# A change to a kernel

A Trainium2 kernel in raw Bass. Each change is traced through the code before it is run; then its result is given, and at the end why.

## The inputs

From the reference program:

~~~python
kernel_name = 'mk_seq_preln_d1_jaxref_r4_f6ece6'
~~~

The reference program's inputs, by name, type and shape:

~~~text
L0_attn_x: float32 [2, 2048, 256]
L0_attn_W1q: float32 [256, 256]
L0_attn_b1q: float32 [256]
L0_attn_W2q: float32 [256, 256]
L0_attn_b2q: float32 [256]
L0_attn_W1k: float32 [256, 256]
L0_attn_b1k: float32 [256]
L0_attn_W2k: float32 [256, 256]
L0_attn_b2k: float32 [256]
L0_attn_W1v: float32 [256, 256]
L0_attn_b1v: float32 [256]
L0_attn_W2v: float32 [256, 256]
L0_attn_b2v: float32 [256]
L0_attn_ln_w: float32 [256]
L0_attn_ln_b: float32 [256]
L0_ffn_tile_sigs: float32 [8, 32]
L0_ffn_W: float32 [8, 256, 256]
L0_ffn_b: float32 [8, 256]
~~~

## The kernel

This version passes the check below. Parts that the changes do not touch are left out, as marked.

~~~python
from contextlib import ExitStack
import concourse.bass as bass
from concourse import mybir
F32 = mybir.dt.float32
F32R = mybir.dt.float32r
I32 = mybir.dt.int32
ALU = mybir.AluOpType
ACT = mybir.ActivationFunctionType
AX_X = mybir.AxisListType.X
P = 128
NB = 2
T = 2048
C = 256
KC = C // P
GT = 512
CH = GT // P
STEPS = NB * T // GT
NT = 8
DP = 32
LOW = 32
EPS = 1e-5
INV_SCALE = float((C * 512) ** -0.5)
NJ = T // P
ROW = C + 2
NPAIR = NJ + NT - 1
FILLS = 16
WARM = (24, 6)
# ... lines 28 to 33 stand in the diff
    rows_sbp = scratch.rearrange("(g c p) (b d) -> g b p c d", p=P, c=CH, b=NB)
    x_gbp = x.rearrange("b (g c p) d -> g b p c d", p=P, c=CH)
    out_rows = out.rearrange("b s d -> (b s) d")
    with ExitStack() as ctx:
        def sb(name, shape, dt=F32):
            return ctx.enter_context(nc.sbuf_tensor(name, shape, dt))
        def sem(name):
            return ctx.enter_context(nc.semaphore(name))
        w_stage = sb("w_stage", [P, 6, KC, C])
        w_all = sb("w_all", [P, NT, 2, KC * C], F32R)
        w_sp = w_all[:, 0:6].rearrange("p m a (k c) -> p m a k c", k=KC)
        wf_sp = w_all
        b_cols = sb("b_cols", [P, 5, KC])
# ... lines 47 to 55 left out
        xres = [sb(f"xres{b}", [P, CH, ROW]) for b in range(NB)]
        xn = sb("xn", [P, CH, C])
        st1 = sb("st1", [P, CH, 6])
# ... lines 59 to 65 stand in the diff
        k32 = sb("k32", [P, KC, GT])
        v32 = sb("v32", [P, CH, C])
        sc32 = sb("sc32", [P, GT])
# ... lines 69 to 78 left out
        sc_ps = ctx.enter_context(nc.psum_tensor("sc_ps", [P, 512], F32))
# ... lines 80 to 87 left out
        bias_in = sem("bias_in")
# ... lines 89 to 95 left out
        var1 = sem("var1")
        rstd1 = sem("rstd1")
        xn_done = sem("xn_done")
        res_done = sem("res_done")
        fill = sem("fill")
# ... lines 101 to 110 left out
        k_lo = sem("k_lo")
        v_sum = sem("v_sum")
        v_hi = sem("v_hi")
        v_lo = sem("v_lo")
# ... lines 115 to 120 left out
        o_ready = sem("o_ready")
# ... lines 122 to 133 left out
        rstd3 = sem("rstd3")
        shift3 = sem("shift3")
        x1_out = [sem(f"x1_out{b}") for b in range(NB)]
# ... lines 137 to 144 stand in the diff
        carved = [0]
        def carve(*dims, parts=P):
            n, at = 1, carved[0]
# ... lines 148 to 151 left out
            return w_flat[0:parts, at:at + n].rearrange(f"p ({' '.join(names)}) -> p {' '.join(names)}",
                                                        **dict(zip(names, dims)))
# ... lines 154 to 189 left out
        rest = sb("rest", [P, NJ])
        lane = sb("lane", [P, P])
        lane_p = sb("lane_p", [P, 1])
        lane_oh = [(xn if j < CH * KC else v32)[:, j // KC % CH, j % KC * P:j % KC * P + P] for j in range(NJ)]
        idx_i = sb("idx_i", [P, NB, NJ], I32)
        x_stage = [xt[i][:, :, :].rearrange("p (t k) c -> p t k c", t=2) for i in range(2)]
        h_stage = h_flat[:, 0:4 * KC * C].rearrange("p (t k c) -> p t k c", t=4, k=KC)
# ... lines 197 to 199 left out
        t_bank = ring + [s_ps[0]]
        y_bank = o_ps + [sc_ps, s_ps[1]]
        attention = ExitStack()
# ... lines 203 to 209 stand in the diff
        scT = sb_a("scT", [P, 2, GT], F32R)
        state = [sb_a(f"state{b}", [P, 2, KC * C], F32R) for b in range(NB)]
        attention.close()
# ... lines 213 to 215 left out
        rv = sem("rv")
        lanes = sem("lanes")
        rp = sem("rp")
# ... lines 219 to 221 left out
        got = [sem(f"got{i}") for i in range(RB)]
        sent = sem("sent")
        rows_in = sem("rows_in")
# ... lines 225 to 233 stand in the diff
        y_ps = sem("y_ps")
        y_done = sem("y_done")
        gate_dve = sem("gate_dve")
# ... lines 237 to 252 left out
        def _(sp):
            def load_x(g, b):
                sp.dma_start(xt[b][:, :, :], x_gbp[bass.ds(g, 1), b].rearrange("g p c d -> p (g c) d")
                             ).then_inc(x_in[b], 16)
            def store(g, b):
                sp.wait_ge(shift3, NB * g + b + 1)
                sp.dma_start(rows_sbp[bass.ds(g, 1), b].rearrange("g p c d -> p (g c) d"), xres[b][:, :, :]
                             ).then_inc(x1_out[b], 16)
            load_x(0, 0)
            for i, w in enumerate((w1[Q], w1[K], w1[V], w2[Q], w2[K], w2[V])):
                sp.dma_start(w_stage[:, i, :, :], w.rearrange("(k p) n -> p k n", p=P)).then_inc(w_in[i], 16)
                if i == 2:
                    load_x(0, 1)
# ... lines 266 to 273 stand in the diff
                    sp.wait_ge(res_done, NB * g + b + 2)
                    load_x(g + 1 + b, 1 - b)
                store(g, b)
            with sp.Fori(0, STEPS // NB - 2) as g:
                for b in range(NB):
                    body(g, b, True, True)
            body(STEPS // NB - 2, 0, True, True)
            body(STEPS // NB - 2, 1, True, False)
            ffn_v = ffn_w.rearrange("t (k p) d -> p t k d", p=P)
            sp.wait_ge(xn_done, STEPS)
            sp.wait_ge(res_done, STEPS)
            for i in range(2):
                sp.dma_start(x_stage[i], ffn_v[:, 2 * i:2 * i + 2]).then_inc(ffn_in[i], 16)
# ... lines 287 to 292 stand in the diff
                sp.dma_start(rows_sbp[STEPS // NB - 1, NB - 1, :, cs, :], xres[NB - 1][:, cs, :]
                             ).then_inc(x1_out[NB - 1], 16)
            def copy_block(n, p):
                sp.wait_ge(rows_in, n + 1)
                sp.dma_start(acc[:, bass.ds(n, 1), :].rearrange("p k (b d) -> p (k b) d", b=NB),
                             rows[:, bass.ds(n, 1), :].rearrange("p k (b d) -> p (k b) d", b=NB)[:, :, 0:C]
                             ).then_inc(copy_in[p], 16)
            def block_there(turn, p):
                sp.wait_ge(copy_in[p], 16 * turn + 16)
                sp.sem_inc(copied, 1)
            copy_block(0, 0)
            with sp.Fori(0, NJ // 2 - 1) as i:
# ... lines 305 to 311 left out
            sp.sem_inc(copied, NPAIR - NJ)
        @block.tensor
        def _(te):
# ... lines 315 to 323 left out
            def front_transposes(s, first):
                te.wait_ge(xn_done, s + 1)
                for k in range(KC):
# ... lines 327 to 330 left out
                    last.then_inc(fill, 1)
            def front_h(s, ms, first):
                for m in ms:
# ... lines 334 to 337 left out
                    for k in range(KC):
                        if m == 0:
                            te.wait_ge(xnT_lo, 2 * s + 1 + k)
                        last = mm3(ring[(2 + m) % 3][:, :], [wpair(m // 2, k, m % 2 * P, m % 2 * P + P)],
                                   [[xnT[:, a, k, :] for a in range(2)]], start=k == 0, stop=k == KC - 1)
                    last.then_inc(fill, 1)
            def front_qk(s, which, first):
# ... lines 345 to 348 left out
                for j in (2 * which, 2 * which + 1):
# ... lines 350 to 353 left out
                    mm3(ring[(8 + j) % 3][:, :], [wpair(3 + which, k, j % 2 * P, j % 2 * P + P) for k in range(KC)],
                        [[hT[:, 2 * which + k, a, :] for a in range(2)] for k in range(KC)]).then_inc(fill, 1)
            def front_v(s, first):
# ... lines 357 to 360 left out
                for j in range(2):
# ... lines 362 to 365 left out
                    for c in (2 * j, 2 * j + 1):
                        last = mm3(ring[j][:, c % 2 * C:c % 2 * C + C],
                                   [[hT[:, 4 + k, a, cols(c)] for a in range(2)] for k in range(KC)],
                                   [wpair(5, k, 0, C) for k in range(KC)])
                    last.then_inc(fill, 1)
            def front_scores(b, s, first):
                te.wait_ge(q_lo, 2 * s + 2)
                te.wait_ge(k_lo, 2 * s + 2)
                if not first:
                    te.wait_ge(sc_mask, s)
                for c in range(CH):
                    last = mm3(sc_ps[:, cols(c)], [[kT[:, a, k, cols(c)] for a in range(2)] for k in range(KC)],
                               [[qT[b][:, a, k, cols(c)] for a in range(2)] for k in range(KC)])
                last.then_inc(scores, 1)
            def front_ktok(s):
                for n in range(2):
# ... lines 382 to 385 left out
                    for i in range(4):
                        last = te.transpose(ring[(14 + n) % 3][:, cols(i)], k32[:, i % 2, cols(2 * n + i // 2)],
                                            ident[:, :])
                    last.then_inc(fill, 1)
            def back_chunk(b, s, c):
# ... lines 391 to 393 left out
                mm3(o, [[qT[b][:, a, k, cols(c)] for a in range(2)] for k in range(KC)],
                    [[state[b][:, a, k * C:k * C + C] for a in range(2)] for k in range(KC)], stop=False)
                if c == 0:
                    te.wait_ge(v_lo, 2 * s + 2)
                    te.wait_ge(ktok_lo, 2 * s + 2)
                vs = [vtok[b][:, a, c, :] for a in range(2)]
                for k in range(KC):
# ... lines 401 to 405 left out
                mm3(o, [[scT[:, a, cols(c)] for a in range(2)]], [vs], start=False).then_inc(o_ready, 1)
            def body(g, b, front, lead, fillers=None):
                s = NB * g + b
                if front:
                    front_transposes(s + 1, False)
                back_chunk(b, s, 0)
                for c in range(1, CH):
                    if front:
                        front_h(s + 1, (2 * c - 2, 2 * c - 1), False)
                    elif fillers:
                        fillers(c - 1)
                    back_chunk(b, s, c)
                if front:
                    front_qk(s + 1, 0, False)
                    front_qk(s + 1, 1, False)
                    front_v(s + 1, False)
                    front_ktok(s + 1)
                    front_scores(1 - b, s + 1, False)
            def route_scores():
                te.wait_ge(rv, 3)
                te.wait_ge(table_in, 16)
                for j in range(NJ):
                    last = te.matmul(sc_ps[:, j * NT:j * NT + NT], peT[:, cols(j)], sgn_r[:, :],
                                     start=True, stop=True)
                last.then_inc(rp, 1)
            def route_counts():
                te.wait_ge(rv, 9)
                te.wait_ge(rconst, 5)
                oh = onehot[:, :, :].rearrange("p t j -> p (t j)")
                te.matmul(sc_ps[:, 128:256], lower[:, :], oh, start=True, stop=True)
                te.matmul(sc_ps[:, 256:384], ones[:, :], oh, start=True, stop=True).then_inc(rp, 1)
            def route_invert():
                te.wait_ge(rv, 23)
                te.wait_ge(sc_mask, STEPS)
                for j in range(NJ):
                    te.wait_ge(lanes, j + 1)
                    last = te.matmul(sc_ps[:, 0:NJ], lane_oh[j], poscol[:, j, :], start=(j == 0),
                                     stop=(j == NJ - 1))
                last.then_inc(rp, 1)
# ... lines 445 to 458 left out
            te.wait_ge(rv, 10)
            front_scores(0, 0, True)
            with te.Fori(0, STEPS // NB - 1) as g:
                for b in range(NB):
                    body(g, b, True, True)
            body(STEPS // NB - 1, 0, True, False)
            def tile_weights(t):
                te.wait_ge(ffn_in[min(t // 2, 2)], 16)
                if t < 3:
                    te.wait_ge(ktok_lo, 2 * STEPS)
                else:
                    te.wait_ge(wf_lo, t - 2)
                for k in range(KC):
                    for o in range(KC):
                        last = te.transpose(ring[t % 3][:, k * C + o * P:k * C + o * P + P],
# ... lines 474 to 483 stand in the diff
                    te.wait_ge(xb_lo, n - RB + 1)
                for b in range(NB):
                    for k in range(KC):
# ... lines 487 to 489 left out
            def block_products(n, p, first):
                t = te.value_load(pair_i[0:1, 0, bass.ds(n, 1)], min_val=0, max_val=NT - 1)
                te.wait_ge(xb_lo, n + 1)
                if not first:
# ... lines 494 to 508 stand in the diff
            def one_slot(turn, j, edge):
                n = RB * turn + j
                if not edge or n < NPAIR:
# ... lines 512 to 516 left out
        def _(act):
            act.dma_start(sig_in[:, :], sigs2).then_inc(sigs_in, 16)
            act.dma_start(b_cols[:, :, :].rearrange("p a k -> p (a k)"), bias_cols).then_inc(small_in, 16)
            act.dma_start(row_stage[:, :, :], rows3.partition_broadcast(P)).then_inc(small_in, 16)
            act.wait_ge(consts, 3)
            nc.scalar.activation(warm[:, :], half[:, 0:1], ACT.Gelu)
            def xnT_rounded(s):
                for k in range(KC):
                    act.wait_ge(fill, FILLS * s + 1 + k)
                    nc.scalar.copy(xnT[:, 0, k, :], ring[k][:, :]).then_inc(xnT_hi, 1)
            def gelus(s, ms):
                for m in ms:
                    act.wait_ge(fill, FILLS * s + 3 + m)
                    nc.scalar.activation(h32[:, m, :], ring[(2 + m) % 3][:, :], ACT.Gelu,
                                         bias=b1c[:, m // 2, m % 2:m % 2 + 1]).then_inc(gelu, 1)
            def h_rounded(s, m):
                act.wait_ge(gelu, 6 * s + m + 1)
                nc.scalar.copy(hT[:, m, 0, :], h32[:, m, :]).then_inc(h_hi, 1)
            def q_rounded(b, s):
                for j in range(2):
                    act.wait_ge(fill, FILLS * s + 9 + j)
                    nc.scalar.activation(qT[b][:, 0, j, :], ring[(8 + j) % 3][:, :], ACT.Identity,
                                         bias=b2c[:, Q, j:j + 1]).then_inc(q_hi, 1)
            def k_rounded(s):
                for j in range(2):
                    act.wait_ge(fill, FILLS * s + 11 + j)
                    nc.scalar.activation(k32[:, j, :], ring[(10 + j) % 3][:, :], ACT.Identity,
                                         bias=b2c[:, K, j:j + 1]).then_inc(k_full, 1)
                    act.wait_ge(k_full, 2 * s + 1 + j)
                    nc.scalar.copy(kT[:, 0, j, :], k32[:, j, :]).then_inc(k_hi, 1)
            def v_rounded(b, s):
                for j in range(2):
                    act.wait_ge(v_sum, 2 * s + 1 + j)
                    nc.scalar.copy(vtok[b][:, 0, 2 * j:2 * j + 2, :], v32[:, 2 * j:2 * j + 2, :]).then_inc(v_hi, 1)
            def scores_rounded(s):
                act.wait_ge(sc_mask, s + 1)
                nc.scalar.copy(scT[:, 0, :], sc32[:, :]).then_inc(sc_hi, 1)
            def ktok_rounded(b, s):
                for n in range(2):
                    act.wait_ge(fill, FILLS * s + 15 + n)
                    nc.scalar.copy(ktok[b][:, 0, 2 * n:2 * n + 2, :],
                                   ring[(14 + n) % 3][:, :].rearrange("p (c d) -> p c d", c=2)
                                   ).then_inc(ktok_hi, 1)
            def state_rounded(b, s, c):
                act.wait_ge(s_ready, 4 * s + c + 1)
                nc.scalar.copy(state[b][:, 0, :], s_ps[b][:, :]).then_inc(s_hi, 1)
            def tile_rounded(ts):
                for t in ts:
                    act.wait_ge(wf_t, t + 1)
                    nc.scalar.copy(wf_sp[:, t, 0, :], ring[t % 3][:, :]).then_inc(wf_hi, 1)
            def body(g, b, front, lead, fillers=None):
                s = NB * g + b
                if front:
                    xnT_rounded(s + 1)
                state_rounded(b, s, 0)
                for c in range(1, CH):
                    if front:
                        for m in (2 * c - 2, 2 * c - 1):
                            gelus(s + 1, (m,))
                            h_rounded(s + 1, m)
                    elif fillers:
                        fillers(c - 1)
                    if front or c < CH - 1:
                        state_rounded(b, s, c)
                if front:
                    q_rounded(1 - b, s + 1)
                    k_rounded(s + 1)
                    v_rounded(1 - b, s + 1)
                    ktok_rounded(1 - b, s + 1)
                    scores_rounded(s + 1)
            for i in range(6):
# ... lines 588 to 592 left out
                nc.scalar.copy(w_sp[:, i, 0, :, :], w_stage[:, i, :, :]).then_inc(w_hi, 1)
# ... lines 594 to 596 left out
            act.wait_ge(rp, 1)
# ... lines 598 to 604 left out
            scores_rounded(0)
            with act.Fori(0, STEPS // NB - 1) as g:
                for b in range(NB):
# ... lines 608 to 615 stand in the diff
                act.wait_ge(rows_in, n + 1)
                if not first:
                    act.wait_ge(xb_t, n - RB + 1)
                for b in range(NB):
                    r = rows[:, bass.ds(k, 1), b * ROW:(b + 1) * ROW].rearrange("p k d -> p (k d)")
                    last = nc.scalar.activation(xnb[p][:, b, :], r[:, 0:C], ACT.Identity, bias=r[:, C:C + 1],
                                                scale=r[:, C + 1:C + 2])
                last.then_inc(xnb_done, 1)
# ... lines 624 to 633 stand in the diff
            block_norm(0, 1, True)
            def one_slot(turn, j, edge):
                n = RB * turn + j
# ... lines 637 to 642 left out
        def _(dve):
# ... lines 644 to 647 left out
            def lead_var(g, b):
# ... lines 649 to 655 left out
                nc.vector.tensor_scalar(ve1[:, :], mv1[:, :, 1], EPS, None, ALU.add).then_inc(var1, 1)
            def lead_norm(g, b, first):
                s = NB * g + b
                dve.wait_ge(rstd1, s + 1)
                if not first:
                    dve.wait_ge(fill, FILLS * (s - 1) + 2)
                for c in range(CH):
                    last = nc.vector.tensor_scalar(xn[:, c, :], xt[b][:, c, :], mv1[:, c, 0:1], rs1[:, c:c + 1],
                                                   ALU.subtract, ALU.mult)
                last.then_inc(xn_done, 1)
            def xnT_rest(s):
                for k in range(KC):
                    dve.wait_ge(xnT_hi, 2 * s + 1 + k)
                    nc.vector.tensor_tensor(xnT[:, 1, k, :], ring[k][:, :], xnT[:, 0, k, :].bitcast(F32),
                                            ALU.subtract).then_inc(xnT_lo, 1)
            def h_rest(s, m):
                dve.wait_ge(h_hi, 6 * s + m + 1)
                nc.vector.tensor_tensor(hT[:, m, 1, :], h32[:, m, :], hT[:, m, 0, :].bitcast(F32),
                                        ALU.subtract).then_inc(h_lo_dve, 1)
            def q_rest(b, s):
                for j in range(2):
                    dve.wait_ge(q_hi, 2 * s + 1 + j)
                    nc.vector.scalar_tensor_tensor(out=qT[b][:, 1, j, :], in0=ring[(8 + j) % 3][:, :],
                                                   scalar=b2c[:, Q, j:j + 1], in1=qT[b][:, 0, j, :].bitcast(F32),
                                                   op0=ALU.add, op1=ALU.subtract).then_inc(q_lo, 1)
            def k_rest(s):
                for j in range(2):
                    dve.wait_ge(k_hi, 2 * s + 1 + j)
                    nc.vector.tensor_tensor(kT[:, 1, j, :], k32[:, j, :], kT[:, 0, j, :].bitcast(F32),
                                            ALU.subtract).then_inc(k_lo, 1)
            def ktok_rest(b, s):
                for n in range(2):
                    dve.wait_ge(ktok_hi, 2 * s + 1 + n)
                    nc.vector.tensor_tensor(ktok[b][:, 1, 2 * n:2 * n + 2, :],
                                            ring[(14 + n) % 3][:, :].rearrange("p (c d) -> p c d", c=2),
                                            ktok[b][:, 0, 2 * n:2 * n + 2, :].bitcast(F32),
                                            ALU.subtract).then_inc(ktok_lo, 1)
            def v_biased(s, j):
                dve.wait_ge(fill, FILLS * s + 13 + j)
                nc.vector.tensor_tensor(v32[:, 2 * j:2 * j + 2, :], ring[j][:, :].rearrange("p (c d) -> p c d", c=2),
                                        b2v_row[:, :].unsqueeze(1).broadcast_to([P, 2, C]),
                                        ALU.add).then_inc(v_sum, 1)
            def scores_masked(s):
                dve.wait_ge(scores, s + 1)
                nc.vector.tensor_tensor(sc32[:, :].rearrange("p (c i) -> p c i", c=CH),
                                        sc_ps[:, :].rearrange("p (c i) -> p c i", c=CH),
                                        tril[:, :].unsqueeze(1).broadcast_to([P, CH, P]), ALU.mult).then_inc(sc_mask, 1)
            def scores_rest(s):
                dve.wait_ge(sc_hi, s + 1)
                nc.vector.tensor_tensor(scT[:, 1, :], sc32[:, :], scT[:, 0, :].bitcast(F32),
                                        ALU.subtract).then_inc(sc_lo, 1)
            def state_rest(b, s, c):
                dve.wait_ge(s_hi, 4 * s + c + 1)
                nc.vector.tensor_tensor(state[b][:, 1, :], s_ps[b][:, :], state[b][:, 0, :].bitcast(F32),
                                        ALU.subtract).then_inc(s_lo, 1)
            def out_centred(s, c):
                o = o_ps[c % 2][:, 0:C]
                dve.wait_ge(o_ready, 4 * s + c + 1)
                nc.vector.bn_stats(st2[:, c, :], o).then_inc(o_stat, 1)
                dve.wait_ge(o_stat, 4 * s + c + 1)
                alone(dve, gate_dve)
                nc.vector.bn_aggr(mv2[:, c, :], st2[:, c, :]).then_inc(o_aggr, 1)
                dve.wait_ge(o_aggr, 4 * s + c + 1)
                nc.vector.scalar_tensor_tensor(out=cen[:, c, :], in0=o, scalar=mv2[:, c, 0:1], in1=lnw_row[:, :],
                                               op0=ALU.subtract, op1=ALU.mult).then_inc(o_cen, 1)
            def out_var(cs=slice(0, CH)):
                nc.vector.tensor_scalar(ve2[:, cs], mv2[:, cs, 1], EPS, None, ALU.add).then_inc(var2, 1)
            def x1_final(g, b, cs, part=0):
                s = NB * g + b
                if cs[0] == 0 or part:
                    dve.wait_ge(rstd2, s + 1 + part)
                    dve.wait_ge(res_done, s + 1)
                for c in cs:
                    nc.vector.scalar_tensor_tensor(out=xres[b][:, c, 0:C], in0=cen[:, c, :],
                                                   scalar=rs2[:, c:c + 1], in1=xres[b][:, c, 0:C],
                                                   op0=ALU.mult, op1=ALU.add).then_inc(x1_made, 1)
# ... lines 732 to 736 left out
            def x1_var(g, b, cs=range(CH), part=0):
                s = NB * g + b + part
# ... lines 739 to 746 left out
                nc.vector.tensor_scalar(ve3[:, cs], mv3[:, cs, 1], EPS, None, ALU.add).then_inc(var3, 1)
            def body(g, b, front, lead, fillers=None):
                s = NB * g + b
                for c in range(1, CH - 1):
                    state_rest(b, s, c)
                    out_centred(s, c)
                    if fillers:
                        fillers(c - 1)
                    if lead and c == 1:
                        for i in range(CH):
                            lead_stat(g + 1, b, i)
                        lead_var(g + 1, b)
                    if lead and c == 2:
                        lead_norm(g + 1, b, False)
                    if front:
                        h_rest(s + 1, 2 * c - 2)
                out_centred(s, CH - 1)
                out_var()
                if front:
                    h_rest(s + 1, 4)
                    q_rest(1 - b, s + 1)
                state_rest(b, s, CH - 1)
                x1_final(g, b, (0, 1))
                if front:
                    k_rest(s + 1)
                    v_biased(s + 1, 0)
                    v_biased(s + 1, 1)
                    ktok_rest(1 - b, s + 1)
                    scores_masked(s + 1)
                x1_final(g, b, (2,))
                if front:
                    scores_rest(s + 1)
                if lead:
                    xnT_rest(s + 2)
                if front:
# ... lines 782 to 791 stand in the diff
                ins.then_inc(rv, 1)
                dve.wait_ge(rv, done[0])
            def tile_rest(ts):
                for t in ts:
                    dve.wait_ge(wf_hi, t + 1)
                    nc.vector.tensor_tensor(wf_sp[:, t, 1, :], ring[t % 3][:, :], wf_sp[:, t, 0, :].bitcast(F32),
                                            ALU.subtract).then_inc(wf_lo, 1)
# ... lines 799 to 804 left out
            def route_signs():
# ... lines 806 to 808 left out
                link(nc.vector.tensor_tensor(sgn_r[:, :], sgn[:, 0, :], sgn[:, 1, :], ALU.subtract))
            def route_argmax():
                dve.wait_ge(rp, 1)
                dve.wait_ge(rconst, 7)
                link(nc.vector.tensor_copy(rsc[:, :, :], sc_ps[:, 0:NJ * NT].rearrange("p (j t) -> p t j", t=NT)))
# ... lines 814 to 817 left out
                link(nc.vector.tensor_tensor(onehot[:, :, :], revt[:, :, :], over_t(rbest[:, :]), ALU.is_equal))
            def route_ranks():
                dve.wait_ge(rp, 2)
                link(nc.vector.tensor_copy(ranks[:, :, :, :].rearrange("p a t j -> p (a t j)"), sc_ps[:, 128:384]))
            def route_starts():
                tot = ranks[:, 1]
                link(nc.vector.tensor_tensor_scan(incl[:, :, :].rearrange("p t j -> p (t j)"),
                                                  keep[:, :, :].rearrange("p t j -> p (t j)"),
                                                  tot.rearrange("p t j -> p (t j)"), 0.0,
                                                  ALU.mult, ALU.add))
                link(nc.vector.tensor_tensor_scan(ends, keep8[:, :], incl[:, :, NJ - 1], 0.0, ALU.mult, ALU.add))
                link(nc.vector.tensor_tensor(starts, ends, incl[:, :, NJ - 1], ALU.subtract))
                link(nc.vector.tensor_tensor(zed[:, :, :], incl[:, :, :], tot, ALU.subtract))
                link(nc.vector.tensor_tensor(zed[:, :, :], zed[:, :, :], over_j(starts), ALU.add))
                link(nc.vector.tensor_tensor(zed[:, :, :], ranks[:, 0], zed[:, :, :], ALU.add))
            def route_slots():
                link(nc.vector.tensor_tensor(slot_t[:, :, :], zed[:, :, :], onehot[:, :, :], ALU.mult))
                link(nc.vector.tensor_reduce(slot[:, :], by_j(slot_t[:, :, :]), AX_X, ALU.add))
                dve.wait_ge(rconst, 8)
                link(nc.vector.tensor_tensor(above[:, :, :], slot[:, :].unsqueeze(2).broadcast_to([P, NJ, NJ + 1]),
                                             edges[:, :, :], ALU.is_ge))
# ... lines 839 to 849 stand in the diff
                link(nc.vector.tensor_tensor(blk_gt[:, :, :], over_j(starts), blk_edge[:, :, :], ALU.is_ge))
                link(nc.vector.tensor_reduce(blk_first, blk_gt[:, :, :], AX_X, ALU.add))
                link(nc.vector.scalar_tensor_tensor(out=pairs8, in0=blk_end, scalar=1.0, in1=blk_first,
                                                    op0=ALU.add, op1=ALU.subtract))
                link(nc.vector.tensor_tensor_scan(upto8, keep8[:, :], pairs8, 0.0, ALU.mult, ALU.add))
                link(nc.vector.tensor_tensor(before8, upto8, pairs8, ALU.subtract))
                link(nc.vector.scalar_tensor_tensor(out=base8, in0=blk_first, scalar=-1.0, in1=before8,
                                                    op0=ALU.add, op1=ALU.subtract))
            def route_pair_values():
# ... lines 859 to 861 left out
                link(nc.vector.tensor_tensor(pair_t[:, :, :], pge[:, 0], pge[:, 1], ALU.subtract))
# ... lines 863 to 866 left out
                link(nc.vector.tensor_reduce(pair_q[:, :, :], pair_m[:, :, :, :], AX_X, ALU.add))
            def route_tables():
                link(nc.vector.tensor_tensor(pair_f[:, 0], pair_q[:, 2], pcol[:, :, 0], ALU.add))
                link(nc.vector.tensor_scalar(pair_f[:, 1], pair_f[:, 0], float(NJ - 1), None, ALU.min))
                link(nc.vector.tensor_scalar(pair_f[:, 2], pair_f[:, 1], float(P), lane_p[:, :], ALU.mult, ALU.add))
                link(nc.vector.tensor_tensor(pair_f[:, 3], pair_f[:, 2], pair_q[:, 0], ALU.is_ge))
                link(nc.vector.tensor_tensor(pair_f[:, 4], pair_f[:, 2], pair_q[:, 1], ALU.is_ge))
# ... lines 874 to 883 stand in the diff
                last = nc.vector.memset(state[b][:, :, :].bitcast(F32), 0.0)
            last.then_inc(s_lo, 1)
            dve.sem_inc(o_cen, 2)
# ... lines 887 to 891 left out
            def weights_rest(ws):
                for i in ws:
                    dve.wait_ge(w_hi, i + 1)
                    nc.vector.tensor_tensor(w_sp[:, i, 1, :, :], w_stage[:, i, :, :],
                                            w_sp[:, i, 0, :, :].bitcast(F32), ALU.subtract).then_inc(w_lo, 1)
# ... lines 897 to 924 left out
            state_rest(0, 0, 0)
            out_centred(0, 0)
            with dve.Fori(0, STEPS // NB - 1) as g:
# ... lines 928 to 946 stand in the diff
            x1_stats(g, b, range(CH - 1))
            x1_var(g, b, range(CH - 1))
# ... lines 949 to 955 stand in the diff
                                        ALU.subtract).then_inc(xb_lo, 1)
            def block_out(n, p, first):
                k = dve.value_load(pair_i[0:1, 1, bass.ds(n, 1)], min_val=0, max_val=NJ - 1)
                dve.wait_ge(copied, n + 1)
                if not first:
                    dve.wait_ge(y_done, n)
                dve.wait_ge(y_ps, n + 1)
# ... lines 963 to 971 stand in the diff
                    block_rest(n, j)
                if not edge or n > 0:
                    block_out(n - 1, (j - 1) % RB, edge and n == 1)
            over_slots(dve, one_slot)
        @block.gpsimd
        def _(pool):
# ... lines 978 to 980 left out
            nc.gpsimd.affine_select(out=ident[:, :], in_=ident[:, :], compare_op=ALU.not_equal, fill=1.0, base=0,
# ... lines 982 to 988 left out
            def residual(g, b, first):
# ... lines 990 to 992 left out
                nc.gpsimd.tensor_tensor(xres[b][:, :, 0:C], xt[b][:, :, :],
                                        lnb_row[:, :].unsqueeze(1).broadcast_to([P, CH, C]),
                                        ALU.add).then_inc(res_done, 1)
            def h_rest(s, m):
                pool.wait_ge(h_hi, 6 * s + m + 1)
                nc.gpsimd.tensor_tensor(hT[:, m, 1, :], h32[:, m, :], hT[:, m, 0, :].bitcast(F32),
                                        ALU.subtract).then_inc(h_lo_pool, 1)
            def v_rest(b, s):
                for j in range(2):
                    pool.wait_ge(v_hi, 2 * s + 1 + j)
                    nc.gpsimd.tensor_tensor(vtok[b][:, 1, 2 * j:2 * j + 2, :], v32[:, 2 * j:2 * j + 2, :],
                                            vtok[b][:, 0, 2 * j:2 * j + 2, :].bitcast(F32),
                                            ALU.subtract).then_inc(v_lo, 1)
# ... lines 1006 to 1008 left out
            def rstd_x1(b, s, cs=slice(0, CH)):
                pool.wait_ge(var3, s + 1)
                nc.gpsimd.tensor_tensor(xres[b][:, cs, C + 1], ve3[:, cs], half[:, cs], ALU.pow).then_inc(rstd3, 1)
# ... lines 1012 to 1018 stand in the diff
                if front:
                    h_rest(s + 1, 1)
                    residual(g + b, 1 - b, False)
# ... lines 1022 to 1029 stand in the diff
            nc.gpsimd.affine_select(out=tril[:, :], in_=tril[:, :], compare_op=ALU.is_ge, fill=0.0, base=0,
                                    pattern=[[1, P]], channel_multiplier=-1).then_inc(consts, 1)
            nc.gpsimd.memset(ones[:, :], 1.0).then_inc(rconst, 1)
            nc.gpsimd.memset(keep8[:, :], 1.0)
# ... lines 1034 to 1036 left out
            nc.gpsimd.affine_select(out=lower[:, :], in_=ones[:, :], compare_op=ALU.is_gt, fill=0.0, base=0,
# ... lines 1038 to 1042 left out
            nc.gpsimd.iota(lane[:, :], [[1, P]], base=0, channel_multiplier=0, **exact)
# ... lines 1044 to 1050 left out
            nc.gpsimd.iota(pcol[:, :, :], [[1, NPAIR], [0, NT]], base=0, channel_multiplier=0, **exact
                           ).then_inc(rconst, 1)
            rstd_lead(1)
            pool.sem_inc(x1_out[1], 16)
# ... lines 1055 to 1078 stand in the diff
                if n >= RB:
                    pool.wait_ge(got[n % RB], 16 * (n // RB))
                    pool.sem_inc(rows_in, 1)
                if n < NJ:
                    pool.indirect_dma_start(out=rows[:, n, :], out_offset=None, in_=scratch,
                                            in_offset=bass.IndirectOffsetOnAxis(ap=idx_i[:, 0, n:n + 1], axis=0)
                                            ).then_inc(got[n % RB], 16)
            pool.sem_inc(rows_in, NPAIR - NJ)
            for n in range(NJ):
                pool.wait_ge(y_done, n + NPAIR - NJ + 1)
                for b in range(NB):
                    pool.indirect_dma_start(out=out_rows, out_offset=bass.IndirectOffsetOnAxis(
                                                ap=idx_i[:, b, n:n + 1], axis=0),
                                            in_=acc[:, n, b * C:(b + 1) * C], in_offset=None).then_inc(sent, 16)
            pool.wait_ge(sent, 16 * NB * NJ)
def position_table(seq, dim):
# ... lines 1095 to 1102 left out
    bits = np.ascontiguousarray(table.T).view(np.uint32)
    hi = ((bits + np.uint32(0x800)) & np.uint32(0xFFFFF000)).view(np.float32)
    return np.concatenate([hi, table.T - hi])
# ... lines 1106 to 1108 left out
def kernel(**inputs):
# ... lines 1110 to 1115 left out
    col = lambda name: x[name].reshape(KC, P).T
    arrays = {
# ... lines 1118 to 1121 left out
        "tile_sigs": _np.concatenate([x['L0_ffn_tile_sigs'].T] * 2),
        "tile_w": x['L0_ffn_W'],
        "tile_b": x['L0_ffn_b'],
        "position_table": position_table(T, DP),
# ... lines 1126 to 1129 left out
    out = nc.dram_tensor("out_0_dram", (NB, T, C), F32, kind="ExternalOutput").ap()
# ... lines 1131 to 1134 left out
~~~

## The check

Each version is built for the chip and then run in the instruction-level simulator with its race detector on. The run must end, and the outputs must be finite and agree with the reference within bounds. A version can fail by a data race, a semaphore race, a deadlock, NaN or inf, wrong values, a read of memory that it has not written, or a refusal by the build. The simulator fills memory that was never written with NaN and refuses most reads of bytes that still belong to an earlier tile. The race detector takes semaphore waits and drains, with what follows from them, as order. Queue order serves between TensorE's matmuls and transposes, except in the row-tile case below; on another engine it does not order a compute instruction's write after an earlier compute instruction's read, whatever the distance. It also counts as data races, when nothing orders them, two engines on one PSUM bank and 32-partition quadrant, reads included; two matmuls from different row tiles of one tiling mode into one bank and quadrant; and two Pool instructions in which different Q7 cores both read or both write the same 16 partitions, the cores being counted from each operand's start partition. A wait on an engine's compute instruction covers its earlier compute instructions. Most reads of SBUF or PSUM bytes last written under another tensor's name are refused, padding included.

## Change 1, to the kernel above

~~~diff
--- before.py
+++ after.py
@@ -28,6 +28,7 @@
 SPLIT = ((0, 0), (0, 1), (1, 0))
 Q, K, V = range(3)
 RB = 4
+ROWS_ROUTED = 25
 ROUTED = 46
 def mk_seq_kernel(nc, x, w1, w2, bias_cols, rows3, sigs2, ffn_w, ffn_b, pe, out):
     scratch = nc.dram_tensor("x1_rows", [T, NB * ROW], F32, kind="Internal").ap()
@@ -59,7 +60,6 @@
         mv1 = sb("mv1", [P, CH, 2])
         ve1 = sb("ve1", [P, CH])
         rs1 = sb("rs1", [P, CH])
-        qT0 = sb("qT0", [P, 2, KC, GT], F32R)
         h32 = sb("h32", [P, 6, GT])
         hT = sb("hT", [P, 6, 2, GT], F32R)
         peT = hT[0:2 * DP, 0:2].rearrange("p m a n -> p (m a n)")
@@ -137,8 +137,8 @@
         sgn = sb("sgn", [2 * DP, 2, NT])
         sgn_r = sb("sgn_r", [2 * DP, NT], F32R)
         sig_in = sb("sig_in", [2 * DP, NT])
-        bias_raw = sb("bias_raw", [LOW + 1, NT * C])
-        bias_hl = qT0[0:LOW + 1, :, :, :].rearrange("p a k n -> p (a k n)")
+        bias_raw = [k32[0:LOW + 1, :, :].rearrange("p k n -> p (k n)"), h32[0:LOW + 1, 4:6, :].rearrange("p m n -> p (m n)")]
+        bias_hl = sb("bias_hl", [LOW + 1, 2, NT * C // 2], F32R)
         ones_r = sb("ones_r", [LOW + 1, P], F32R)
         h_flat = h32[:, :, :].rearrange("p m n -> p (m n)")
         w_flat = w_stage[:, :, :, :].rearrange("p a k c -> p (a k c)")
@@ -203,7 +203,7 @@
         def sb_a(name, shape, dt):
             return attention.enter_context(nc.sbuf_tensor(name, shape, dt))
         xnT = sb_a("xnT", [P, 2, KC, GT], F32R)
-        qT = [qT0, sb_a("qT1", [P, 2, KC, GT], F32R)]
+        qT = [sb_a(f"qT{b}", [P, 2, KC, GT], F32R) for b in range(NB)]
         kT = sb_a("kT", [P, 2, KC, GT], F32R)
         ktok = [sb_a(f"ktok{b}", [P, 2, CH, C], F32R) for b in range(NB)]
         vtok = [sb_a(f"vtok{b}", [P, 2, CH, C], F32R) for b in range(NB)]
@@ -225,9 +225,9 @@
         xnb_done = sem("xnb_done")
         copy_in = [sem(f"copy_in{i}") for i in range(2)]
         copied = sem("copied")
-        bias_zero = sem("bias_zero")
         bias_hi = sem("bias_hi")
         bias_lo = sem("bias_lo")
+        ones_set = sem("ones_set")
         xb_t = sem("xb_t")
         xb_hi = sem("xb_hi")
         xb_lo = sem("xb_lo")
@@ -266,8 +266,6 @@
             sp.wait_ge(xn_done, 1)
             sp.wait_ge(res_done, 1)
             load_x(1, 0)
-            for at in (0, LOW):
-                sp.dma_start(bias_raw[at:at + 1, :], ffn_b.rearrange("(a t) d -> a (t d)", a=1)).then_inc(bias_in, 16)
             def body(g, b, front, lead):
                 if lead:
                     sp.wait_ge(xn_done, NB * g + b + 2)
@@ -287,6 +285,11 @@
             sp.wait_ge(h_lo_dve, 3 * STEPS)
             sp.wait_ge(h_lo_pool, 3 * STEPS)
             sp.dma_start(h_stage, ffn_v[:, 4:8]).then_inc(ffn_in[2], 16)
+            sp.wait_ge(k_lo, 2 * STEPS)
+            sp.wait_ge(fill, FILLS * STEPS)
+            for i in range(2):
+                sp.dma_start(bias_raw[i], ffn_b.rearrange("(i t) d -> i (t d)", i=2)[i].partition_broadcast(LOW + 1)
+                             ).then_inc(bias_in, 16)
             body(STEPS // NB - 1, 0, True, False)
             for part, cs in enumerate((slice(0, CH - 1), slice(CH - 1, CH))):
                 sp.wait_ge(shift3, STEPS + part)
@@ -474,10 +477,14 @@
                                             ffn_stage[t][:, o, cols(k)], ident[:, :])
                 last.then_inc(wf_t, 1)
             def fillers(n):
-                for t in range(3 * n, min(3 * n + 3, NT)):
-                    tile_weights(t)
+                if n == 0:
+                    for t in range(3):
+                        tile_weights(t)
+                if n == 1:
+                    route_invert()
             body(STEPS // NB - 1, 1, False, False, fillers)
-            route_invert()
+            for t in range(3, NT):
+                tile_weights(t)
             def block_transposes(n, p, first):
                 te.wait_ge(xnb_done, n + 1)
                 if not first:
@@ -494,15 +501,15 @@
                     te.wait_ge(y_done, n - RB + 1)
                 for b in range(NB):
                     te.matmul(y_bank[p][:, b * C:b * C + C], ones_r[:, :],
-                              bias_hl[:, bass.ds(t * C, C)], start=True, stop=False)
+                              bias_hl[:, :, :].rearrange("p i n -> p (i n)")[:, bass.ds(t * C, C)], start=True, stop=False)
                     last = mm3(y_bank[p][:, b * C:b * C + C],
                                [[xbT[p][:, a, b * C + k * P:b * C + k * P + P] for a in range(2)] for k in range(KC)],
                                [[wf_sp[:, bass.ds(t, 1), a, k * C:k * C + C].rearrange("p t c -> p (t c)")
                                  for a in range(2)] for k in range(KC)], start=False)
                 last.then_inc(y_ps, 1)
             te.wait_ge(wf_lo, NT)
-            te.wait_ge(bias_lo, 1)
-            te.wait_ge(bias_hi, 2)
+            te.wait_ge(bias_lo, 2)
+            te.wait_ge(ones_set, 2)
             te.wait_ge(o_cen, 4 * STEPS + 2)
             te.wait_ge(s_lo, 4 * STEPS)
             te.wait_ge(rv, ROUTED)
@@ -608,8 +615,13 @@
                     body(g, b, True, True)
             body(STEPS // NB - 1, 0, True, False)
             def fillers(n):
-                tile_rounded(range(3 * n, min(3 * n + 3, NT)))
+                if n == 0:
+                    tile_rounded(range(3))
             body(STEPS // NB - 1, 1, False, False, fillers)
+            act.wait_ge(bias_in, 32)
+            for i in range(2):
+                nc.scalar.copy(bias_hl[:, i, :], bias_raw[i]).then_inc(bias_hi, 1)
+            tile_rounded(range(3, NT))
             def block_norm(turn, p, first):
                 n = RB * turn + p
                 k = act.value_load(pair_i[0:1, 1, bass.ds(n, 1)], min_val=0, max_val=NJ - 1)
@@ -624,10 +636,6 @@
             def block_rounded(n, p):
                 act.wait_ge(xb_t, n + 1)
                 nc.scalar.copy(xbT[p][:, 0, :], t_bank[p][:, :]).then_inc(xb_hi, 1)
-            act.wait_ge(bias_in, 32)
-            act.wait_ge(bias_zero, 1)
-            for at in (LOW, 0):
-                nc.scalar.copy(bias_hl[at:at + 1, :], bias_raw[at:at + 1, :]).then_inc(bias_hi, 1)
             act.wait_ge(rp, 3)
             act.wait_ge(rv, ROUTED)
             block_norm(0, 0, True)
@@ -782,10 +790,12 @@
                     state_rest(1 - b, s + 1, 0)
                     out_centred(s + 1, 0)
                 x1_final(g, b, (3,))
+                if front and not lead:
+                    tile_rest((0,))
+                    state_rest(1 - b, s + 1, 1)
+                    out_centred(s + 1, 1)
                 x1_stats(g, b)
                 x1_var(g, b)
-                if fillers:
-                    fillers(CH - 2)
             done = [0]
             def link(ins):
                 done[0] += 1
@@ -839,11 +849,14 @@
                 link(nc.vector.tensor_reduce(nblk[:, :], above[:, :, 1:NJ], AX_X, ALU.add))
                 link(nc.vector.scalar_tensor_tensor(out=rest[:, :], in0=nblk[:, :], scalar=-float(P), in1=slot[:, :],
                                                     op0=ALU.mult, op1=ALU.add))
-            def route_blocks():
                 link(nc.vector.tensor_tensor(inblk[:, :, :], above[:, :, 0:NJ], above[:, :, 1:NJ + 1],
                                              ALU.subtract))
                 link(nc.vector.tensor_tensor(poscol[:, :, :], inblk[:, :, :],
                                              posn[:, :].unsqueeze(2).broadcast_to([P, NJ, NJ]), ALU.mult))
+            def route_rows():
+                dve.wait_ge(rp, 3)
+                link(nc.vector.tensor_copy(idx_i[:, 0], sc_ps[:, 0:NJ]))
+                link(nc.vector.tensor_scalar(idx_i[:, 1], sc_ps[:, 0:NJ], float(T), None, ALU.add))
             def route_pairs():
                 link(nc.vector.tensor_tensor(blk_gt[:, :, :], over_j(ends), blk_edge[:, :, :], ALU.is_gt))
                 link(nc.vector.tensor_reduce(blk_end, blk_gt[:, :, :], AX_X, ALU.add))
@@ -874,10 +887,6 @@
                 link(nc.vector.tensor_tensor(mask[:, :], pair_f[:, 3], pair_f[:, 4], ALU.subtract))
                 link(nc.vector.tensor_copy(pair_i[:, 0], pair_q[0:1, 3]))
                 link(nc.vector.tensor_copy(pair_i[:, 1], pair_f[0:1, 1]))
-            def route_rows():
-                dve.wait_ge(rp, 3)
-                link(nc.vector.tensor_copy(idx_i[:, 0], sc_ps[:, 0:NJ]))
-                link(nc.vector.tensor_scalar(idx_i[:, 1], sc_ps[:, 0:NJ], float(T), None, ALU.add))
             for b in range(NB):
                 nc.vector.memset(s_ps[b][:, :], 0.0).then_inc(zeroed, 1)
             for b in range(NB):
@@ -928,19 +937,15 @@
                 for b in range(NB):
                     body(g, b, True, True)
             def route_more(n):
-                (route_starts, route_slots, route_blocks)[n]()
+                if n < 2:
+                    (route_starts, route_slots)[n]()
             body(STEPS // NB - 1, 0, True, False, route_more)
-            def fillers(n):
-                tile_rest(range(3 * n, min(3 * n + 3, NT)))
             g, b, s = STEPS // NB - 1, NB - 1, STEPS - 1
-            for c in range(1, CH - 1):
-                state_rest(b, s, c)
-                out_centred(s, c)
-                fillers(c - 1)
-                (route_pairs, route_pair_values)[c - 1]()
+            state_rest(b, s, 2)
+            out_centred(s, 2)
             out_var(slice(0, CH - 1))
-            fillers(CH - 2)
-            route_tables()
+            route_rows()
+            tile_rest((1, 2))
             x1_final(g, b, range(CH - 1))
             out_centred(s, CH - 1)
             out_var(slice(CH - 1, CH))
@@ -949,7 +954,14 @@
             x1_final(g, b, (CH - 1,), 1)
             x1_stats(g, b, (CH - 1,))
             x1_var(g, b, (CH - 1,), 1)
-            route_rows()
+            for t, part in zip(range(3, NT), (route_pairs, route_pair_values, route_tables, None, None)):
+                tile_rest((t,))
+                if part:
+                    part()
+            for i in range(2):
+                dve.wait_ge(bias_hi, i + 1)
+                nc.vector.tensor_tensor(bias_hl[LOW:LOW + 1, i, :], bias_raw[i][LOW:LOW + 1, :],
+                                        bias_hl[LOW:LOW + 1, i, :].bitcast(F32), ALU.subtract).then_inc(bias_lo, 1)
             def block_rest(n, p):
                 dve.wait_ge(xb_hi, n + 1)
                 nc.vector.tensor_tensor(xbT[p][:, 1, :], t_bank[p][:, :], xbT[p][:, 0, :].bitcast(F32),
@@ -963,9 +975,6 @@
                 result = acc[:, bass.ds(k, 1), :].rearrange("p k n -> p (k n)")
                 nc.vector.scalar_tensor_tensor(out=result, in0=y_bank[p][:, :], scalar=mask[:, bass.ds(n, 1)],
                                                in1=result, op0=ALU.mult, op1=ALU.add).then_inc(y_done, 1)
-            dve.wait_ge(bias_hi, 1)
-            nc.vector.tensor_tensor(bias_hl[LOW:LOW + 1, :], bias_raw[LOW:LOW + 1, :],
-                                    bias_hl[LOW:LOW + 1, :].bitcast(F32), ALU.subtract).then_inc(bias_lo, 1)
             def one_slot(turn, j, edge):
                 n = RB * turn + j
                 if not edge or n < NPAIR:
@@ -1012,7 +1021,10 @@
                 pool.wait_ge(rstd3, s + 1)
                 nc.gpsimd.tensor_tensor(xres[b][:, cs, C], nm3[:, cs], xres[b][:, cs, C + 1], ALU.mult
                                         ).then_inc(shift3, 1)
-            def body(g, b, front, lead):
+            def lane_onehots(js):
+                for j in js:
+                    nc.gpsimd.tensor_scalar(lane_oh[j], lane[:, :], rest[:, j:j + 1], None, ALU.is_equal).then_inc(lanes, 1)
+            def body(g, b, front, lead, lanes_too=False):
                 s = NB * g + b
                 if lead:
                     rstd_lead(s + 2)
@@ -1022,8 +1034,15 @@
                     h_rest(s + 1, 3)
                     h_rest(s + 1, 5)
                 rstd_out(s)
+                if lanes_too:
+                    pool.wait_ge(rv, 21)
+                    pool.wait_ge(fill, FILLS * (s + 1) + 2)
+                    lane_onehots(range(NJ // 2))
                 if front:
                     v_rest(1 - b, s + 1)
+                if lanes_too:
+                    pool.wait_ge(v_lo, 2 * (s + 2))
+                    lane_onehots(range(NJ // 2, NJ))
                 rstd_x1(b, s)
             pool.wait_ge(consts, 3)
             rstd_lead(0)
@@ -1055,24 +1074,20 @@
             for m in (1, 3, 5):
                 h_rest(0, m)
             v_rest(0, 0)
+            nc.gpsimd.memset(ones_r[:, :].bitcast(F32), 0.0).then_inc(ones_set, 1)
+            pool.wait_ge(ones_set, 1)
+            nc.gpsimd.memset(ones_r[0:1, :].bitcast(F32), 1.0)
+            nc.gpsimd.memset(ones_r[LOW:LOW + 1, :].bitcast(F32), 1.0).then_inc(ones_set, 1)
             with pool.Fori(0, STEPS // NB - 1) as g:
                 for b in range(NB):
                     body(g, b, True, True)
-            body(STEPS // NB - 1, 0, True, False)
-            pool.wait_ge(o_ready, 4 * STEPS - 4)
-            nc.gpsimd.memset(bias_hl.bitcast(F32), 0.0)
-            nc.gpsimd.memset(ones_r[:, :].bitcast(F32), 1.0).then_inc(bias_zero, 1)
-            pool.wait_ge(rv, 21)
-            pool.wait_ge(v_lo, 2 * STEPS)
-            pool.wait_ge(fill, FILLS * STEPS)
-            for j in range(NJ):
-                nc.gpsimd.tensor_scalar(lane_oh[j], lane[:, :], rest[:, j:j + 1], None, ALU.is_equal).then_inc(lanes, 1)
+            body(STEPS // NB - 1, 0, True, False, True)
             parts = (slice(0, CH - 1), slice(CH - 1, CH))
             for part in range(2):
                 rstd_out(STEPS - 1 + part, parts[part])
             for part in range(2):
                 rstd_x1(NB - 1, STEPS - 1 + part, parts[part])
-            pool.wait_ge(rv, ROUTED)
+            pool.wait_ge(rv, ROWS_ROUTED)
             for b in range(NB):
                 pool.wait_ge(x1_out[b], 16 * (STEPS // NB + 2 * b))
             for n in range(NJ + RB):
~~~

### Trace

1. The diff, hunk by hunk.
- `ROWS_ROUTED = 25` is added as a new `rv` threshold.
- `qT0` is removed. `bias_raw` becomes views of `k32[0:33]` and `h32[0:33, 4:6]`. `bias_hl` becomes its own F32R tensor [33, 2, 1024].
- Both `qT` tiles move into the `attention` stack.
- Semaphore `bias_zero` goes and `ones_set` comes.
- SP: the bias load moves behind `k_lo` and `fill` waits, as two broadcast DMAs on `bias_in`.
- PE: `route_invert` moves into `fillers(1)`, and tiles 3 to 7 follow the last body. New waits are `bias_lo >= 2` and `ones_set >= 2`.
- ACT: tiles 0 to 2 run in `fillers(0)`, then the bias copies, then tiles 3 to 7.
- DVE: `tile_rest((0,))` and chunk 1 of step 7 are hoisted into body (3,0). `route_blocks` merges into `route_slots`. `route_rows` moves earlier. The pair routing moves later.
- Pool: the `lane_oh` writes move into body (3,0), in two halves. `ones_r` becomes a selector of rows 0 and 32. The gather waits `rv >= 25`.

2. Constants: STEPS = 8, CH = 4, KC = 2, NJ = 16, `FILLS * STEPS` = 128.

3. SBUF. Removed are `qT0` (8 KiB) and `bias_raw` (8 KiB). Added are `bias_hl` (8 KiB) and `qT0` inside the attention stack (8 KiB). Before `attention.close()` the total is 8 KiB smaller. The tensors allocated after the close are left out, so that total cannot be formed.

4. The bias loads.
- `k32` per partition is 2×512 = 1024 floats. `h32[:, 4:6]` is also 1024. Each matches four tiles × 256.
- The last readers of `k32` are ACT's copy, `k_rest` and the PE `front_ktok` transposes. `k_lo >= 16` covers the first two. `fill >= 128` covers the transposes.
- `h_stage` covers `h_flat[0:2048]`, which is m = 0..3, so it is disjoint from m = 4, 5.
- The readers of m = 4, 5 are covered by the earlier SP waits `h_lo_dve >= 24` and `h_lo_pool >= 24`.
- ACT waits `bias_in >= 32`, the full count of both DMAs.
- `bias_hl` is written whole by ACT before DVE reads row 32 under `bias_hi >= i + 1`. PE's `bias_lo >= 2` follows from both.
- Numerically, the selector `ones_r` sums row 0 (hi) and row 32 (lo), and the other rows are finite and multiplied by zero.

5. `ones_r` memsets. The zero fill is followed by `pool.wait_ge(ones_set, 1)`. Then one memset starts at partition 0 and one at partition 32, with no wait between them. They touch partitions 0 and 32, which are different 16-partition groups. No two cores write the same group, and `ones_set >= 2` covers both.

6. `rv` counts. `route_invert` waits 23 for `poscol`, and Pool waits 21 for `rest`. `inblk` is 22 and `poscol` is 23, in the same order as before. `route_rows` now follows directly as links 24 and 25, which gives `ROWS_ROUTED = 25`. The total of 46 is unchanged. The gather reads only `idx_i[:, 0]`, so 25 suffices.

7. Can the new orderings form a cycle?
- DVE's hoisted `tile_rest((0,))` needs `wf_hi >= 1`, then `wf_t >= 1`, then `ffn_in[0]` and `ktok_lo >= 16`. DVE produced `ktok_lo` earlier in the same body. SP issues `ffn_in` after `xn_done >= 8` and `res_done >= 8`, which come before the store that waits `shift3 >= 7`.
- PE's `route_invert` needs `lanes >= 16`. Pool's second half needs `v_lo >= 16`, which follows `front_v(7)` on PE and lies earlier.
- Pool's `rstd_out(6)` needs `out_var` of step 6, which also lies earlier.
- DVE's `route_rows` waits `rp >= 3` after `out_centred(7, 2)`. PE runs `fillers(1)` before `back_chunk(1, 7, 2)`, so this order is consistent.
- PE tile 3 waits `wf_lo >= 1`, tile 4 waits 2, and tile 5 waits 3. These come from `tile_rest((0,))` and `tile_rest((1, 2))`. Tiles 6 and 7 wait 4 and 5, from the late loop.
- ACT's `bias_in` wait depends only on SP waits that are met by then. The chain has no cycle.

8. PSUM `sc_ps`. `route_invert` waits `sc_mask >= 8`, and `route_rows` reads under `rp >= 3`. Reuse as `y_bank[2]` follows `rv >= ROUTED`. The ring banks for tiles 0 to 2 keep `ktok_lo >= 16`. These accesses are ordered.

9. First half of the lane one-hots. `lane_oh[j]` for j < 8 lies in `xn`. The last readers of `xn` are the PE transposes of step 7. Pool waits `fill >= 16 * 7 + 2 = 114`, which is exactly the second transpose of step 7. That wait also covers `xn_done >= 8`, so the write after read is closed.

10. Second half of the lane one-hots. For j ≥ 8 the target is `v32`. The readers of `v32` are ACT's `v_rounded` and Pool's `v_rest`. `v_lo >= 2 * (6 + 2) = 16` covers both, through `v_hi`.

11. Neighbours on Pool. Consecutive `tensor_scalar` instructions all start at partition 0, so each core keeps its own 16 partitions. The constants `lane` and `rest` live outside anything rewritten here. The carving of `w_flat` is left out.

12. The hoisted `out_centred(7, 1)` writes `st2[:, 1]`, `mv2[:, 1]` and `cen[:, 1]` on DVE. Are the step-6 readers ordered before it?
- `cen[:, 1]` was read by `x1_final(3, 0, (0, 1))`, a DVE instruction that increments `x1_made`.
- `mv2[:, :, 1]` was read by `out_var()`. `x1_final` waits `rstd2 >= 7`, which follows `var2` through Pool, so that read is covered.
- For `cen`, the write is preceded by DVE's own waits `o_stat` and `o_aggr >= 4s + c + 1` on later DVE instructions. A wait on an engine's compute instruction covers its earlier compute instructions, so the read is ordered.

13. `state_rest(1, 7, 1)` waits `s_hi >= 30`. ACT issues `fillers(0)` and then `state_rounded(1, 7, 1)`. PE's tiles 0 to 2 precede `back_chunk(1, 7, 1)`, and they wait only on `ffn_in` and `ktok_lo`. The counts of `s_lo`, `o_stat` and `o_cen` keep their sequence: (7,0), (7,1), (7,2), (7,3).

14. The earlier gather into `rows`, now at `rv >= 25`.
- The definition of `rows` is left out. If it reuses attention space, its DMA writes must follow the last attention reads.
- Pool waits `x1_out[1] >= 16 * 6`, which needs `shift3` for the last part. That follows `out_centred(7, 3)`, which follows PE's final `back_chunk`. All attention readers are therefore covered.
- The dropped coverage concerns `route_pairs` through `route_tables` and `tile_rest` for tiles 3 to 7, which are now later. The pair routing uses carved `w_stage` space, and PE's transposes for these tiles read `h_stage` and `x_stage`. Whether `rows` or `acc` alias any of these is in lines left out.
- Readers of `pair_i` on ACT and PE still wait `ROUTED`. DVE's own `value_load` follows the link waits.

15. The removed Pool wait `o_ready >= 28` guarded only the memset into `qT0`, which is gone. PE's removed `bias_hi >= 2` follows from `bias_lo >= 2`.

16. Weighing. The printed lines show no certain fault. The riskiest new accesses are the lane writes into `xn`, closed by `fill >= 114`, and the bias DMA into `k32`, closed by `k_lo >= 16` with `fill >= 128`. A possible race remains if `rows` aliases late-used staging. A possible build refusal remains over the 33-partition F32R copy or the space after the close. The forecast is a pass.

Verdict before the run: it passes the check (chance of passing: 62 in 100).

### Result

The version failed with a data race.

~~~text
RaceCondition: Serialization hazard (Pool instruction with Q7 core 0 writing SBUF partitions 32-47 then Pool instruction with Q7 core 2 writing SBUF partitions 32-47): the earlier instruction is Pool instruction #35 and engine Pool is only synchronized with Pool instructions through #33 when the current instruction issues; two Q7 cores both reading, or both writing, the same 16 SBUF partitions at the same time can corrupt data and hang the Pool engine (seen on trn2 hardware). Make the Pool engine wait for the earlier instruction's completion before it issues the current one.
Earlier instruction:
I-4092 :  PL Memset out=[dt.float32@ones_r_set+4096:[[128, 1], [1, 128]]] mode=Const constant=1065353216  update:S[ones_set]++1
Current instruction:
I-4103 :  PL TensorTensor wait:S[var1]>=R[Pool_tmp_4100] out=[dt.float32@rs1_set:[[4, 128], [1, 4]]] in=[dt.float32@ve1_set:[[4, 128], [1, 4]], dt.float32@half_set:[[4, 128], [1, 4]]] op=AluOpType.pow  update:S[rstd1]++1
~~~

## Trying a fix

The message pairs two Pool writes on SBUF partitions 32-47. The earlier, #35, is the change's `nc.gpsimd.memset(ones_r[LOW:LOW + 1, :].bitcast(F32), 1.0)`: its operand starts at partition 32, so Q7 core 0 serves 32-47. The current one is the `pow` into `rs1`, which starts at partition 0, so core 2 serves 32-47. Its only printed wait is on `var1`, and Pool is synchronized only through #33, which fits the zero fill waited for by `pool.wait_ge(ones_set, 1)`. Step 5 compared the memsets with each other and not with the next full-height instruction, the first iteration's `rstd_lead`. Pool needs a wait on #35 before that. Placed directly behind the memset and ahead of `Fori`, it runs once and also covers the memset of row 0. No other printed Pool compute operand starts above partition 0.

~~~diff
--- before.py
+++ after.py
@@ -1079,4 +1079,5 @@
             nc.gpsimd.memset(ones_r[0:1, :].bitcast(F32), 1.0)
             nc.gpsimd.memset(ones_r[LOW:LOW + 1, :].bitcast(F32), 1.0).then_inc(ones_set, 1)
+            pool.wait_ge(ones_set, 2)
             with pool.Fori(0, STEPS // NB - 1) as g:
                 for b in range(NB):
~~~

The two increments of `ones_set` make exactly 2, both from Pool memsets that wait on nothing behind the new line, so the wait ends and orders #35 before the `pow`. PE's own wait for 2 is unchanged, and no space is added. The remaining risk is a second fault hidden so far in the last steps: the earlier gather at `rv >= 25`, the bias loads into `k32` and `h32`, or the hoisted chunk. The printed waits appear to cover these, but some aliases are left out. Chance of passing: 77 in 100.

The patched version passed the check.

The run confirms the fault and its cure: the wait orders #35 before the loop's first `pow`, though the patched version was not run on a chip. The wait stands once, outside the loop. The two one-row memsets stay unordered with each other, on different partition groups, which the check allows. The aliases feared in the forecast raised no fault.

## Why change 1 failed

The deciding rule comes from the check: two Pool instructions in which different Q7 cores both write the same 16 partitions need order between them, with cores counted from each operand's start partition.

In the passing kernel the `ones_r` memset started at partition 0 and came after the loop, so its cores lined up with those of the full-height instructions around it.

The Trainium skill, "GPSIMD Engine Reference", agrees that consecutive Pool instructions are no barrier between cores. On trn2 such a meeting has been seen to corrupt data and hang the engine, as the message says; whether the cores meet depends on timing.

The trace in hindsight. Step 5 went wrong. It compared the two one-row memsets only with each other: "No two cores write the same group, and `ones_set >= 2` covers both." That holds for that pair and for TensorE's read, but `ones_set >= 2` was a wait on TensorE and ordered nothing on Pool. Step 11, "Neighbours on Pool", visited only the `tensor_scalar` one-hots. The lines to look at were the partition-32 memset, `with pool.Fori(...)` directly behind it, and the `rstd_lead(s + 2)` that opens the body. The definition of `rstd_lead` is left out; that it issues the `pow` is read from the message, but the full-height Pool writes printed in the same body, such as `h_rest`, start at partition 0 as well.

Step 3 is also false: 16 KiB leave and 16 KiB arrive, so the total before `attention.close()` is unchanged. The 8 KiB saving appears after the close. Two smaller slips did no harm: step 1 says both `qT` tiles move, but `qT1` was already in the attention stack, and step 13 lists (7,3) for `s_lo`, whose last `state_rest` is (7,2).

In step 16, "The printed lines show no certain fault" is false for the same reason as step 5. Its named risks (`rows` aliasing, a build refusal) were not met: the patched version leaves those lines unchanged and passes the check.

To carry over. When a change adds or moves a Pool instruction, count its cores from the start partition of each operand. Compare reads with reads and writes with writes, against every Pool instruction before and after it, those of a following loop included, unless a Pool wait or drain between the two covers the earlier one. Where different cores of two Pool compute instructions share a group of 16 partitions, Pool must wait for the earlier instruction's completion, or for that of a Pool compute instruction between the two, or drain, before it issues the later one.
